# A change to a kernel

A Trainium2 kernel in raw Bass. Each change is traced through the code before it is run; then its result is given, and at the end why.

## The inputs

From the reference program:

~~~python
kernel_name = 'mk_prb_d1_jaxref_r8_275fd1'
~~~

The reference program's inputs, by name, type and shape:

~~~text
L0_attn_x: float32 [2, 1024, 128]
L0_attn_Wq: float32 [128, 1024]
L0_attn_Wk: float32 [128, 1024]
L0_attn_Wv: float32 [128, 1024]
L0_attn_Wproj: float32 [1024, 128]
L0_attn_q_rms_w: float32 [64]
L0_attn_k_rms_w: float32 [64]
L0_attn_omega: float32 [16]
L0_attn_u: float32 [16, 64]
L0_ffn_gate_weight: float32 [32, 128]
L0_ffn_gate_up_proj: float32 [32, 192, 128]
L0_ffn_down_proj: float32 [32, 128, 96]
~~~

## The kernel

This version passes the check below. Parts that the changes do not touch are left out, as marked.

~~~python
import concourse.bass as bass
from concourse import mybir
from contextlib import ExitStack
B, T, C = 2, 1024, 128
H, D = 16, 64
E, TOPK, CAP, F = 32, 8, 128, 96
P = 128
N = B * T
NT = N // P
TB = T // P
NPAIR = B * H // 2
ROW = C + E
NROWS = N + CAP
CH = 512
AUG = 64
MROW = 96
NEG = -1.0e30
K_ID, K_NP, K_SLOT, K_ONES, K_UM, K_SL, K_OWN = 0, 128, 129, 257, 385, 387, 419
# ... lines 19 to 27 left out
STC = []
for _c in range(2):
    for _jb in range(TB):
        _q0 = max(P * _jb, CH * _c)
        if _q0 < CH * (_c + 1):
            STC += [(_jb, _c, _q0, CH * (_c + 1) - _q0, _q0 == P * _jb)]
NC = len(STC)
assert NC == len(MAXC) == 12
ADDED = [_i for _i, _s in enumerate(STC) if _s[0] > 0]
NA = len(ADDED)
RING = 3
HALF_DONE = max(_i for _i, _s in enumerate(STC) if _s[1] == 0)
# ... lines 40 to 53 stand in the diff
def use(name, p):
    k = PLACE[name, p]
    return k % 2, k + 1, k // 2
def wait(eng, sem, value):
    if value > 0:
        eng.wait_ge(sem, value)
def layer(nc, x, w3, wproj, qw, kw, om, u, gwt, gup, dwn, cst, augq, out):
    f32, r32, bf16, u32 = mybir.dt.float32, mybir.dt.float32r, mybir.dt.bfloat16, mybir.dt.uint32
    ALU, ACT, AX = mybir.AluOpType, mybir.ActivationFunctionType, mybir.AxisListType
    ctx = ExitStack()
    with ctx:
        def sb(name, shape, dt=f32):
            return ctx.enter_context(nc.sbuf_tensor(name, shape, dt))
        def sem(name):
            return ctx.enter_context(nc.semaphore(name))
        table = nc.dram_tensor("token_table", [NROWS, ROW], f32).ap()
        total = nc.dram_tensor("residual_and_experts", [NROWS, C], f32).ap()
        K = sb("consts", [P, K_END])
        ident = K[:, K_ID:K_ID + P]
# ... lines 73 to 86 left out
        PRT = sb("probs", [P, 2 * RING * CH])
        PR = PRT[:, :].rearrange("p (i a w) -> p i a w", a=2, w=CH)
        PS = sb("prob_sums", [P, 2, T])
# ... lines 90 to 101 stand in the diff
        HIT = sb("qk_hi", [P, N], r32)
        HI = HIT[:, :].rearrange("p (a t) -> p a t", a=2)
        GT = sb("gate_work", [P, 2, 2 * TB])
# ... lines 105 to 116 stand in the diff
        Y = sb("y", [P, T])
        wp = sb("w_proj", [P, C])
        idxT = sb("slot_token", [P, E], u32)
        idxc = [sb(f"slot_token_pair{i}", [P, 2], u32) for i in range(2)]
        G = [sb(f"gathered{i}", [P, 2, ROW]) for i in range(2)]
# ... lines 122 to 125 left out
        SG = SGP[0:F, :, :]
        YW = sb("expert_rows", [P, 2, C])
        xf = HIT[:, :].bitcast(f32)
        def inside(host, *sizes):
            at = [sum(sizes[:i]) for i in range(len(sizes) + 1)]
            return [host[:, at[i]:at[i + 1]] for i in range(len(sizes))]
        XW, ONES = inside(ACC, NT * ROW, CH)
        XW = XW.rearrange("p (t r) -> p t r", r=ROW)
        prob, repl, chosen = (m.rearrange("p (t e) -> p t e", e=E)
                              for m in inside(HIT[:, :].bitcast(f32), NT * E, NT * E, NT * E))
        CUM = PRT[:, 0:N + CAP]
# ... lines 137 to 147 left out
        SM = ctx.enter_context(nc.psum_tensor("SM", [P, 2, CH], f32))
        ST = ctx.enter_context(nc.psum_tensor("ST", [P, 2, CH], f32))
        AV = ctx.enter_context(nc.psum_tensor("AV", [P, T], f32))
        XB = ctx.enter_context(nc.psum_tensor("XB", [P, 2, CH], f32))
        S = {n: sem(n) for n in (
# ... lines 153 to 156 left out
            "u_psum", "u_ln", "u_ready", "rows_ready", "rows_in", "ones_ready", "bias_zero", "acc_zero", "wts_ready",
            "eps_ready",
            "spare_ready", "spare_free0", "spare_free1",
            "w_hi_ready", "w_lo_ready", "wv_hi_ready", "wv_lo_ready", "raw_ready", "sq_ready", "rs_ln", "rs_ready",
# ... lines 161 to 167 stand in the diff
        block = ctx.enter_context(nc.Block())
        main_in = [S["main_in0"], S["main_in1"]]
        gather_in = [S["gather_in0"], S["gather_in1"]]
        MAIN, CROSS = 2 * 16, 4 * 16
        def batch(s):
            return s // (H // 2)
        def pair(s):
            return s % (H // 2)
        def probs(s, i):
            jb, c, q0, w, _ = STC[i]
            if jb == 0:
                return PS[:, :, q0:q0 + w]
            return PR[:, (NA * s + ADDED.index(i)) % RING, :, 0:w]
        @block.sync
        def _(sp):
            sp.dma_start(X[:, :, :], x.rearrange("(t p) c -> p t c", p=P)).then_inc(S["x_in"], 16)
            for dst, src in ((K[:, :], cst[:, 0:K_END]), (masks, cst[:, K_END:K_ALL]), (rows_f, augq),
                             (qwk[:, 0:1], qw), (qwk[:, 1:2], kw),
                             (omE[:, 0, :], om), (uc[:, 0, :], u), (gw[:, :], gwt)):
                sp.dma_start(dst, src).then_inc(S["const_in"], 16)
            def load_w(p):
                if p < NPAIR:
# ... lines 190 to 200 stand in the diff
                sp.wait_ge(S["hi_ready"], 2 * p + 2)
                for a in range(2):
                    for t in (1, 0):
                        sp.dma_start((QM, KM)[t][b][0:D, a, :].bitcast(f32), HI[D * a:D * a + D, t, :].bitcast(f32)
                                     ).then_inc(main_in[a], 16)
                for t in (1, 0):
                    for a in range(2):
                        sp.dma_start((QX, KX)[t][b][D * (1 - t):D * (2 - t), a, :].bitcast(f32),
                                     HI[D * a:D * a + D, t, :].bitcast(f32)).then_inc(S["cross_hi_in"], 16)
                for t in (1, 0):
                    sp.wait_ge(S[("lo_q_ready", "lo_k_ready")[t]], p + 1)
# ... lines 212 to 229 left out
            for b in range(2):
                for a in range(2):
                    sp.dma_start(QM[b][AUG:MROW, a, :].bitcast(f32), rows[0:MROW - AUG, :].bitcast(f32)
                                 ).then_inc(S["rows_in"], 16)
                    sp.dma_start(KM[b][MROW:MROW + 1, a, :].bitcast(f32),
                                 rows[MROW - AUG:MROW - AUG + 1, :].bitcast(f32)).then_inc(S["rows_in"], 16)
            sp.wait_ge(S["wts_ready"], 1)
            sp.dma_start(table[0:N, :].rearrange("(t p) c -> p t c", p=P), XW[:, :, :]).then_inc(S["table_out"], 16)
            spread(0)
            load_w(2)
            load_wv(1)
            for s in range(NPAIR):
                if s + 1 < NPAIR:
# ... lines 243 to 249 stand in the diff
            sp.wait_ge(S["scatter_done"], 32 * NPAIR)
            sp.dma_start(res, total[0:N, :].rearrange("(t p) c -> p t c", p=P)).then_inc(S["res_in"], 16)
            for g in range(4):
                sp.wait_ge(S["final_ready"], g + 1)
                sp.dma_start(out[g * CH:(g + 1) * CH, :].rearrange("(t p) c -> p t c", p=P),
                             fin[:, 4 * g:4 * g + 4, :]).then_inc(S["out_out"], 16)
            sp.wait_ge(S["out_out"], 64)
            sp.wait_ge(S["table_out"], 32)
            sp.wait_ge(S["total_out"], 32)
        @block.tensor
        def _(pe):
            mm = nc.tensor.matmul
            def mm3(o, whi, wlo, xhi, xlo):
                mm(o, wlo, xhi, start=True, stop=False)
                mm(o, whi, xlo, start=False, stop=False)
                return mm(o, whi, xhi, start=False, stop=True)
            taken = [0]
            def spare(name, p):
                bank, ready, earlier = use(name, p)
                taken[0] += 1
                assert ready == taken[0], (name, p)
                wait(pe, spare_free[bank], earlier)
                return XB[:, bank, :]
            def project(p, t):
                pe.wait_ge(S["w_hi_ready"], p + 1)
                pe.wait_ge(S["w_lo_ready"], p + 1)
                for c in range(2):
# ... lines 277 to 310 stand in the diff
                if g % NC == 0:
                    pe.wait_ge(main_in[a], MAIN * (p + 1))
                if g == 0:
                    pe.wait_ge(S["bias_rows_0"], 2 * (p + 1))
                    pe.wait_ge(S["bias_rows_1"], 2 * (p + 1))
                wait(pe, S["max_taken"], 2 * NC * p + g - 1)
# ... lines 317 to 325 stand in the diff
                wait(pe, S["probs_ready"], 2 * NC * s + 2 * i + a - 1)
                o = ST[:, a, 0:w]
                keys = slice(jb * P, (jb + 1) * P)
                mm(o, KX[b][:, a, keys], QX[b][:, a, q0:q0 + w], start=True, stop=False)
                last = mm(o, KM[b][0:MROW + 1, a, keys], QM[b][0:MROW + 1, a, q0:q0 + w], start=False, stop=not diag)
                if not diag:
                    last.then_inc(S["scores"], 1)
                elif a == 1:
                    for h in range(2):
                        mm(ST[:, h, 0:P], ident_b, mask_kq, start=False, stop=True).then_inc(S["scores"], 1)
            def values_product(s, i):
# ... lines 337 to 348 stand in the diff
                o = spare(f"sum{c}", s)
                pe.wait_ge(S["sums_added"], NA * s + (HALF_ADDED if c == 0 else NA))
                for a in range(2):
                    last = mm(o[D * a:D * a + D, :], ones_col[:, :], PS[:, a, c * CH:(c + 1) * CH], start=True, stop=True)
                last.then_inc(S["spare_ready"], 1)
            def moe_step(s, step):
                b = s % 2
                if step == 2:
                    pe.wait_ge(gather_in[b], 32 * (s // 2 + 1))
                    o = spare("mx", s)
                    for e in range(2):
                        last = nc.tensor.transpose(o[:, e * P:(e + 1) * P], G[b][:, e, 0:C], ident)
                    last.then_inc(S["spare_ready"], 1)
                elif step == 6:
                    pe.wait_ge(S["xg_ready"], s + 1)
                    pe.wait_ge(S["we_in"], 32 * (s + 1))
                    o = spare("mgu", s)
                    for gu in range(2):
                        for e in range(2):
                            at = gu * 2 * CAP + e * CAP
# ... lines 369 to 375 stand in the diff
                        last = mm(o[:, e * C:(e + 1) * C], SG[:, 2, e * CAP:(e + 1) * CAP], wdn[b][:, e, :],
                                  start=True, stop=True)
                    last.then_inc(S["spare_ready"], 1)
            def project_out(p):
                pe.wait_ge(S["y_ready"], 2 * p + 2)
                pe.wait_ge(S["wp_in"], 16 * (p + 1))
                for c in range(2):
                    o = spare(f"pr{c}", p)
                    mm(o, wp[:, :], Y[:, c * CH:(c + 1) * CH], start=True, stop=True).then_inc(S["spare_ready"], 1)
# ... lines 385 to 387 left out
            for g in range(4):
                pe.wait_ge(S["xn_ready"], g + 1)
                wait(pe, S["xt_copied"], g - 1)
                for j in range(4):
                    last = nc.tensor.transpose(ST[:, g % 2, j * P:(j + 1) * P], XW[:, 4 * g + j, 0:C], ident)
                last.then_inc(S["xt_psum"], 1)
            for t in range(NT):
                if t % 4 == 0:
                    pe.wait_ge(S["xt_copied"], t // 4 + 1)
                last = mm(SM[:, 0, t * E:(t + 1) * E], xf[:, t * P:(t + 1) * P], gw[:, :], start=True, stop=True)
# ... lines 398 to 407 left out
            for g in range(4):
                o = (ST, SM)[g // 2][:, g % 2, :]
                for j in range(4):
                    last = mm(o[:, j * P:(j + 1) * P],
# ... lines 412 to 418 stand in the diff
            for g in range(6):
                max_chunk(0, g)
            project(1, 1)
# ... lines 422 to 424 left out
            head_norm(1, 1)
            for g in range(12, 18):
                max_chunk(0, g)
# ... lines 428 to 437 stand in the diff
                nxt, prep = s + 1 < NPAIR, s + 2 < NPAIR
                for i in range(NC):
                    if i == 0:
                        pe.wait_ge(S["mrow_in"], 16 * (s + 1))
                        pe.wait_ge(S["cross_hi_in"], CROSS * (s + 1))
                        pe.wait_ge(S["cross_lo_in"], CROSS * (s + 1))
                    maxima = MAXIMA.get(i, ()) if nxt else ()
# ... lines 445 to 453 stand in the diff
                        values_product(s - 1, NC - 1)
                    if maxima:
                        max_chunk(s + 1, maxima[-2 if len(maxima) == 4 else 1])
                    if i == 0 and nxt:
                        bias_rows(s + 1)
                    if i == 1 and prep:
                        project(s + 2, 0)
                    if i == 2 and s > 0:
# ... lines 462 to 471 stand in the diff
                        moe_step(s, i)
# ... lines 473 to 488 stand in the diff
            row_sums(NPAIR - 1, 1)
            project_out(NPAIR - 1)
            pe.wait_ge(S["proj_added"], 2 * NPAIR)
            for g in range(4):
                o = spare("ft", g)
                for j in range(4):
                    t = 4 * g + j
                    last = nc.tensor.transpose(o[:, j * P:(j + 1) * P], acc[:, t * P:(t + 1) * P], ident)
                last.then_inc(S["spare_ready"], 1)
        @block.scalar
        def _(act):
            fn = nc.scalar.activation
            def taken(name, p):
                bank, ready, _ = use(name, p)
                act.wait_ge(S["spare_ready"], ready)
                return XB[:, bank, :], spare_free[bank]
            def split_weights(p):
                act.wait_ge(S["w_in"], 16 * (p + 1))
# ... lines 507 to 516 stand in the diff
                if t == 1 and p > 0:
                    act.wait_ge(S["spare_ready"], use("gate", p - 1)[1])
                for c in range(2):
                    o, free = taken(f"{'qk'[t]}{c}", p)
                    fn(RAW[:, t, c * CH:(c + 1) * CH], o, ACT.Copy).then_inc(S["raw_ready"], 1)
                    act.wait_ge(S["raw_ready"], 4 * p + 2 * (1 - t) + c + 1)
                    act.sem_inc(free, 1)
            def square(p, t):
                fn(SQ[:, t, :], RAW[:, t, :], ACT.Square).then_inc(S["sq_ready"], 1)
            def inverse_rms(p, t):
                done = 4 * p + 2 * (1 - t)
                for c in range(2):
                    o, _ = taken(f"n{'qk'[t]}{c}", p)
# ... lines 530 to 532 left out
            def round_off(p, t):
                act.wait_ge(S["qk_ready"], 4 * p + 2 * (2 - t))
                for a in range(2):
                    wait(act, main_in[a], MAIN * p)
                wait(act, S["cross_hi_in"], CROSS * p)
                fn(HI[:, t, :], RAW[:, t, :], ACT.Copy).then_inc(S["hi_ready"], 1)
            def softplus(p):
                o, _ = taken("gate", p)
                fn(GT[:, 0, :], o[:, 0:2 * TB], ACT.Abs).then_inc(S["gate_abs"], 1)
                act.wait_ge(S["gate_abs"], p + 1)
                fn(GT[:, 1, :], GT[:, 0, :], ACT.Exp, scale=-1.0).then_inc(S["gate_exp"], 1)
                act.wait_ge(S["gate_exp"], p + 1)
# ... lines 545 to 562 stand in the diff
            def inverse_sums(s, c):
                o, free = taken(f"sum{c}", s)
                wait(act, S["y_ready"], 2 * s - 1 + c)
                half = RL[:, c * CH:(c + 1) * CH]
                fn(half, o, ACT.Ln).then_inc(S["sum_ln"], 1)
                act.wait_ge(S["sum_ln"], 2 * s + c + 1)
                act.sem_inc(free, 1)
                fn(half, half, ACT.Exp, scale=-1.0).then_inc(S["sum_inv"], 1)
            def take_gathered(s):
                o, free = taken("mx", s)
# ... lines 573 to 575 left out
            def silu(s):
                bank, ready, _ = use("mgu", s)
# ... lines 578 to 583 left out
            def exponentials(s, i):
                jb, c, _, w, _ = STC[i]
# ... lines 586 to 633 left out
            split_weights(2)
            inverse_rms(1, 1)
# ... lines 636 to 644 stand in the diff
            act.wait_ge(S["total_out"], 32)
            for s in range(NPAIR):
                nxt, prep = s + 1 < NPAIR, s + 2 < NPAIR
                for i in range(NC):
# ... lines 649 to 655 left out
                    if i == 2 and s > 0:
                        inverse_sums(s - 1, 1)
                    if i == 2:
                        take_gathered(s)
                    if i == 3 and prep:
# ... lines 661 to 666 stand in the diff
                        silu(s)
                    if i == 7 and prep:
# ... lines 669 to 682 stand in the diff
            inverse_sums(NPAIR - 1, 1)
        @block.vector
        def _(dve):
            v = nc.vector
            def taken(name, p):
                bank, ready, _ = use(name, p)
# ... lines 689 to 695 stand in the diff
                GS = 4
                dve.wait_ge(S["gate_ln"], p + 1)
                bank = use("gate", p)[0]
                logit, g, g_slope, g_pos = (XB[:, bank, 2 * TB * k:2 * TB * (k + 1)] for k in range(4))
                v.scalar_tensor_tensor(g, logit, 0.0, GT[:, 0, :], op0=ALU.max, op1=ALU.add).then_inc(S["gs"], 1)
                dve.wait_ge(S["gs"], step(1))
                g3 = g_slope.rearrange("p (j a) -> p j a", a=2)
                j3 = g_pos.rearrange("p (j a) -> p j a", a=2)
                v.tensor_tensor(g3, g.rearrange("p (j a) -> p j a", a=2),
                                omE[:, 0, 2 * p:2 * p + 2].unsqueeze(1).to_broadcast([P, TB, 2]), ALU.mult
                                ).then_inc(S["gs"], 1)
                dve.wait_ge(S["gs"], step(2))
# ... lines 708 to 719 stand in the diff
            def scale(p, t):
                for c in range(2):
                    bank = use(f"n{'qk'[t]}{c}", p)[0]
                    done = 4 * p + 2 * (1 - t) + c + 1
                    half = RAW[:, t, c * CH:(c + 1) * CH]
                    dve.wait_ge(S["rs_ready"], done)
                    v.scalar_tensor_tensor(half, half, qwk[:, 2 - t:3 - t], XB[:, bank, :],
                                           op0=ALU.mult, op1=ALU.mult).then_inc(S["qk_ready"], 1)
                    dve.wait_ge(S["qk_ready"], done)
# ... lines 729 to 746 stand in the diff
                ib, j0, w, diag = MAXC[i]
                o = mcol[:, TB * a + ib:TB * a + ib + 1] if ib < 4 else mx[:, a, ib - 4, j0 // CH:j0 // CH + 1]
                if g == 0:
# ... lines 750 to 756 stand in the diff
                if i == NC - 1:
                    dve.wait_ge(S["max_taken"], 2 * NC * p + g + 1)
                    v.tensor_reduce(mcol[:, TB * a + 4:TB * a + 8], mx[:, a, :, :], axis=AX.X, op=ALU.max
                                    ).then_inc(S["max_ready"], 1)
            def normalise(s, c):
                dve.wait_ge(S["sum_inv"], 2 * s + c + 1)
                dve.wait_ge(S["pv_done"], NC * s + (HALF_DONE + 1 if c == 0 else NC))
                wait(dve, S["proj_added"], 2 * s)
                half = slice(c * CH, (c + 1) * CH)
                v.tensor_tensor(Y[:, half], AV[:, half], RL[:, half], ALU.mult).then_inc(S["y_ready"], 1)
            def add_projection(p):
                for c in range(2):
                    o, free = taken(f"pr{c}", p)
# ... lines 770 to 773 left out
            def add(s, i):
                jb, c, q0, w, _ = STC[i]
# ... lines 776 to 782 left out
            def expert_hidden(s):
                bank, ready, _ = use("mgu", s)
# ... lines 785 to 792 left out
            def expert_rows(s):
                o, free = taken("meo", s)
                wait(dve, S["scatter_done"], 32 * s)
                for e in range(2):
                    last = v.tensor_scalar(YW[:, e, :], o[:, e * C:(e + 1) * C],
                                           G[s % 2][:, e, 2 * s + C + e:2 * s + C + e + 1], None, ALU.mult)
                last.then_inc(S["yw_ready"], 1)
                dve.wait_ge(S["yw_ready"], s + 1)
                dve.sem_inc(free, 1)
# ... lines 802 to 824 left out
            for t in range(NT):
                last = v.tensor_scalar(XW[:, t, 0:C], X[:, t, :], mv[:, t, 0:1], rs[:, 1, t:t + 1],
# ... lines 827 to 850 left out
            def choose():
# ... lines 852 to 861 left out
                for g in range(4):
                    last = v.tensor_copy(selr[:, :, g, :], chosen)
# ... lines 864 to 879 left out
            def find_slots(h):
                last = v.max_index(idx[:, 8 * h:8 * h + 8], own_slot_no[:, 8 * h:8 * h + 8], CUM)
# ... lines 882 to 890 left out
            dve.wait_ge(S["bias_zero"], 1)
# ... lines 892 to 897 left out
                max_chunk(0, g)
            scale(1, 1)
# ... lines 900 to 908 stand in the diff
                nxt, prep = s + 1 < NPAIR, s + 2 < NPAIR
                for i in range(NC):
                    maxima = MAXIMA.get(i, ()) if nxt else ()
                    for g in maxima[0:1]:
                        max_chunk(s + 1, g)
                    if i == 6 and prep:
                        scale(s + 2, 1)
                    if i == 8 and prep:
                        scale(s + 2, 0)
                    for g in maxima[1:2]:
                        max_chunk(s + 1, g)
                    if i == 0 and nxt:
                        take_bias(s + 1)
                    if i == 3 and prep:
# ... lines 923 to 950 stand in the diff
            for g in range(4):
                o, free = taken("ft", g)
# ... lines 953 to 955 left out
                dve.sem_inc(free, 1)
        @block.gpsimd
        def _(pool):
            g_ = nc.gpsimd
            g_.memset(ZR[:, :], 0.0).then_inc(S["zero_ready"], 1)
            g_.memset(eps[:, :], 1e-5).then_inc(S["eps_ready"], 2)
            g_.memset(ones_col[:, :], 1.0).then_inc(S["ones_ready"], 1)
# ... lines 963 to 969 stand in the diff
                                ).then_inc(S["w_lo_ready"], 1)
            def split_values(p):
                pool.wait_ge(S["wv_hi_ready"], p + 1)
                g_.tensor_tensor(vl[:, :], vraw[:, :], vh[:, :].bitcast(f32), ALU.subtract
                                ).then_inc(S["wv_lo_ready"], 1)
            def low(p, t):
                pool.wait_ge(S["hi_ready"], 2 * p + 2 - t)
                wait(pool, S["cross_lo_in"], CROSS * p)
# ... lines 978 to 997 left out
            def add(s, i):
                jb, c, q0, w, _ = STC[i]
# ... lines 1000 to 1020 left out
            for s in range(NPAIR):
                for i in range(NC):
# ... lines 1023 to 1028 left out
                    if i == 4 and s + 1 < NPAIR:
                        gather(s + 1)
                    if i == 4 and s + 3 < NPAIR:
# ... lines 1032 to 1039 stand in the diff
_INPUTS = ("x", "w3", "wproj", "qw", "kw", "om", "u", "gwt", "gup", "dwn", "cst", "augq")
def _constants(np):
    p, q = np.arange(P)[:, None], np.arange(P)[None, :]
    k = np.zeros((P, K_ALL), np.float32)
    k[:, K_ID:K_ID + P] = p == q
    k[:, K_MR:K_MR + P] = np.where(q > p, NEG, 0.0)
# ... lines 1046 to 1090 left out
~~~

## The check

Each version is built for the chip and then run in the instruction-level simulator with its race detector on. The run must end, and the outputs must be finite and agree with the reference within bounds. A version can fail by a data race, a semaphore race, a deadlock, NaN or inf, wrong values, a read of memory that it has not written, or a refusal by the build. The simulator fills memory that was never written with NaN and refuses most reads of bytes that still belong to an earlier tile.

## Change 1, to the kernel above

~~~diff
--- before.py
+++ after.py
@@ -40,14 +40,15 @@
 HALF_ADDED = sum(_i <= HALF_DONE for _i in ADDED)
 MAXIMA = {2: range(0, 2), 3: range(2, 4), 4: range(4, 8), 5: range(8, 12), 6: range(12, 16), 7: range(16, 20),
           8: range(20, 24)}
-PREP = ["k0", "k1", "q0", "q1", "nk0", "nk1", "nq0", "nq1", "gate"]
-PERIOD = [("aug0", 1), ("aug1", 1), ("q0", 2), ("q1", 2), ("sum1", -1), ("mx", 0), ("v0", 1), ("pr0", -1), ("pr1", -1),
-          ("nk0", 2), ("nk1", 2), ("mgu", 0), ("nq0", 2), ("nq1", 2), ("gate", 2), ("v1", 1), ("mrow", 1), ("meo", 0),
-          ("sum0", 0), ("k0", 3), ("k1", 3)]
-ORDER = [(_n, 0) for _n in PREP + ["aug0", "aug1"]] + [(_n, 1) for _n in PREP[:-1]]
-ORDER += [("mrow", 0), ("v0", 0), ("v1", 0), ("gate", 1), ("k0", 2), ("k1", 2)]
+PREP = ["k0", "k1", "q0", "q1", "nk0", "nk1", "nq0", "nq1"]
+PERIOD = [("aug", 1), ("q0", 2), ("q1", 2), ("sum1", -1), ("mx", 0), ("va", 0), ("pr0", -1), ("pr1", -1), ("sum0", 0),
+          ("nk0", 2), ("nk1", 2), ("mgu", 0), ("nq0", 2), ("nq1", 2), ("meo", 0), ("gate", 2), ("vb", 0), ("k0", 3),
+          ("k1", 3)]
+USES = {"gate": NPAIR + 1, "va": NPAIR - 2, "vb": NPAIR - 2}
+ORDER = [(_n, 0) for _n in PREP + ["gate", "aug"]] + [(_n, 1) for _n in PREP + ["gate"]]
+ORDER += [("va", -2), ("vb", -2), ("va", -1), ("vb", -1), ("k0", 2), ("k1", 2)]
 for _s in range(NPAIR):
-    ORDER += [(_n, _s + _d) for _n, _d in PERIOD if 0 <= _s + _d < NPAIR]
+    ORDER += [(_n, _s + _d) for _n, _d in PERIOD if 0 <= _s + _d < USES.get(_n, NPAIR)]
 ORDER += [("sum1", NPAIR - 1), ("pr0", NPAIR - 1), ("pr1", NPAIR - 1)] + [("ft", _g) for _g in range(4)]
 PLACE = {_u: _k for _k, _u in enumerate(ORDER)}
 assert len(PLACE) == len(ORDER)
@@ -90,12 +91,14 @@
         X = PRT[:, 0:N].rearrange("p (t c) -> p t c", c=C)
         ACC = sb("attn_out_T", [P, 4 * T])
         acc = ACC[:, 0:N]
-        R = ACC[:, 3 * T:4 * T].rearrange("p (j r) -> p j r", r=P)
+        RT = sb("bias_columns", [P, TB * 64])
+        R = RT[:, :].rearrange("p (j r) -> p j r", r=P)
+        R4 = RT[:, :].rearrange("p (t a r) -> p t a r", a=2, r=32)
         xh, xl = sb("xn_hi", [P, N], r32), sb("xn_lo", [P, N], r32)
         wraw = sb("w_raw", [P, 2 * P])
         wh, wl = sb("w_hi", [P, 2 * P], r32), sb("w_lo", [P, 2 * P], r32)
-        vraw = sb("wv_raw", [P, P])
-        vh, vl = sb("wv_hi", [P, P], r32), sb("wv_lo", [P, P], r32)
+        vraw = sb("wv_raw", [P, 2 * P])
+        vh, vl = sb("wv_hi", [P, 2 * P], r32), sb("wv_lo", [P, 2 * P], r32)
         RAW = sb("qk", [P, 2, T])
         SQ = sb("qk_sq", [P, 2, T])
         LO = sb("qk_lo", [P, 2, T])
@@ -105,12 +108,12 @@
         QM, KM = ([sb(f"{n}{i}", [P, 2, T], r32) for i in range(2)] for n in ("QM", "KM"))
         XX = [sb(f"cross{i}", [P, 2, 2, T], r32) for i in range(2)]
         QX, KX = ([XX[i][:, k, :, :] for i in range(2)] for k in range(2))
-        V = [sb(f"v{i}", [P, TB, 2, D]) for i in range(2)]
+        V = [m.rearrange("p (k t a d) -> p k t a d", k=2, a=2, d=D)
+             for m in (sb("values", [P, 2 * T])[:, :], ACC[:, 2 * T:4 * T])]
         ones_col = sb("ones_columns", [P, D])
         mx = sb("row_max_halves", [P, 2, 4, 2])
         mcol = sb("row_max", [P, 2 * TB])
         causal = sb("causal_of_max", [P, CH])
-        biased = sb("causal_scores", [P, 2, CH], bf16)
         mrow = sb("minus_max_row", [2 * TB, P], r32)
         RLT = sb("inverse_sums", [P, T], r32)
         RL = RLT[:, :].bitcast(f32)
@@ -161,7 +164,7 @@
             "qk_ready", "hi_ready", "lo_k_ready", "lo_q_ready", "main_in0", "main_in1", "cross_hi_in", "cross_lo_in",
             "v_ready", "u2_ready", "gate_abs", "gate_exp", "gate_ln", "gs", "causal_ready",
             "bias_ready", "bias_rows_0", "bias_rows_1",
-            "max_scores", "max_taken", "max_ready", "mrow_ready", "mrow_in", "scores", "probs_ready",
+            "max_scores", "max_taken", "max_ready", "mrow_psum", "mrow_ready", "mrow_in", "scores", "probs_ready",
             "pv_done", "sums_added", "sum_ln", "sum_inv", "y_ready", "proj_added",
             "idxc_ready", "xg_ready", "sg_exp", "sg", "h_ready", "yw_ready", "scatter_done", "final_ready", "res_in")}
         spare_free = [S["spare_free0"], S["spare_free1"]]
@@ -190,11 +193,13 @@
                     wait(sp, S["w_hi_ready"], p)
                     wait(sp, S["w_lo_ready"], p)
                     sp.dma_start(wraw[:, :], w3[pair(p), :, 0:2 * P]).then_inc(S["w_in"], 16)
-            def load_wv(p):
-                if p < NPAIR:
-                    wait(sp, S["wv_hi_ready"], p)
-                    wait(sp, S["wv_lo_ready"], p)
-                    sp.dma_start(vraw[:, :], w3[pair(p), :, 2 * P:3 * P]).then_inc(S["wv_in"], 16)
+            def load_wv(m):
+                if 2 * m < NPAIR:
+                    wait(sp, S["wv_hi_ready"], m)
+                    wait(sp, S["wv_lo_ready"], m)
+                    for k in range(2):
+                        sp.dma_start(vraw[:, k * P:(k + 1) * P], w3[pair(2 * m + k), :, 2 * P:3 * P]
+                                     ).then_inc(S["wv_in"], 16)
             def spread(p):
                 b = p % 2
                 wait(sp, S["scores"], 2 * NC * (p - 1))
@@ -243,7 +248,8 @@
                     spread(s + 1)
                 load_w(s + 3)
                 load_experts(s)
-                load_wv(s + 2)
+                if s % 2 == 1:
+                    load_wv((s + 3) // 2)
                 if s >= 1:
                     sp.wait_ge(S["spare_ready"], use("pr1", s - 1)[1])
                 sp.dma_start(wp[:, :], wproj[pair(s), :, :]).then_inc(S["wp_in"], 16)
@@ -277,34 +283,37 @@
                     o = spare(f"{'qk'[t]}{c}", p)
                     w, tokens = slice(t * P, (t + 1) * P), slice(batch(p) * T + c * CH, batch(p) * T + (c + 1) * CH)
                     mm3(o, wh[:, w], wl[:, w], xh[:, tokens], xl[:, tokens]).then_inc(S["spare_ready"], 1)
-            def values(p, c):
-                if c == 0:
-                    pe.wait_ge(S["wv_hi_ready"], p + 1)
-                    pe.wait_ge(S["wv_lo_ready"], p + 1)
-                o = spare(f"v{c}", p)
-                for j in range(4):
-                    at = batch(p) * T + c * CH + j * P
-                    last = mm3(o[:, j * P:(j + 1) * P], xh[:, at:at + P], xl[:, at:at + P], vh[:, :], vl[:, :])
+            def values(s, h):
+                m = s // 2 + 1
+                if s % 2 == 0 and h == 0:
+                    pe.wait_ge(S["wv_hi_ready"], m + 1)
+                    pe.wait_ge(S["wv_lo_ready"], m + 1)
+                o = spare(("va", "vb")[h], s)
+                for j in range(2):
+                    at = batch(2 * m) * T + (4 * (s % 2) + 2 * h + j) * P
+                    last = mm3(o[:, 2 * j * P:2 * (j + 1) * P], xh[:, at:at + P], xl[:, at:at + P], vh[:, :], vl[:, :])
                 last.then_inc(S["spare_ready"], 1)
             def head_norm(p, t):
                 pe.wait_ge(S["sq_ready"], 2 * p + 2 - t)
                 for c in range(2):
                     o = spare(f"n{'qk'[t]}{c}", p)
                     mm(o, blk_ones, SQ[:, t, c * CH:(c + 1) * CH], start=True, stop=True).then_inc(S["spare_ready"], 1)
-            def gate(p):
-                pe.wait_ge(S["qk_ready"], 4 * p + 2)
-                pe.wait_ge(S["u2_ready"], p + 1)
-                o = spare("gate", p)
-                for j in range(TB):
+            def gate(p, blocks):
+                if blocks[0] == 0:
+                    pe.wait_ge(S["qk_ready"], 4 * p + 2)
+                    pe.wait_ge(S["u2_ready"], p + 1)
+                    spare("gate", p)
+                o = XB[:, use("gate", p)[0], :]
+                for j in blocks:
                     last = mm(o[:, 2 * j:2 * j + 2], RAW[:, 1, j * P:(j + 1) * P], U2[:, :], start=True, stop=True)
-                last.then_inc(S["spare_ready"], 1)
+                if blocks[-1] == TB - 1:
+                    last.then_inc(S["spare_ready"], 1)
             def bias_rows(p):
                 pe.wait_ge(S["bias_ready"], p + 1)
-                for c in range(2):
-                    o = spare(f"aug{c}", p)
-                    for j in range(4):
-                        last = nc.tensor.transpose(o[:, j * P:(j + 1) * P], R[:, 4 * c + j, :], ident)
-                    last.then_inc(S["spare_ready"], 1)
+                o = spare("aug", p)
+                for j in range(TB // 2):
+                    last = nc.tensor.transpose(o[:, j * P:(j + 1) * P], R[:, j, :], ident)
+                last.then_inc(S["spare_ready"], 1)
             def max_chunk(p, g):
                 b, a = p % 2, g // NC
                 ib, j0, w, _ = MAXC[g % NC]
@@ -317,9 +326,12 @@
                 mm(SM[:, g % 2, 0:w], QM[b][0:MROW, a, ib * P:(ib + 1) * P], KM[b][0:MROW, a, j0:j0 + w],
                    start=True, stop=True).then_inc(S["max_scores"], 1)
             def max_row(p):
-                o = spare("mrow", p)
                 pe.wait_ge(S["max_ready"], 2 * (p + 1))
-                nc.tensor.transpose(o[0:2 * TB, 0:P], mcol[:, :], ident).then_inc(S["spare_ready"], 1)
+                if p + 1 == NPAIR:
+                    spare("gate", p + 1)
+                o = XB[:, use("gate", p + 1)[0], :]
+                last = nc.tensor.transpose(o[0:2 * TB, P:2 * P], mcol[:, :], ident)
+                last.then_inc(S["spare_ready" if p + 1 == NPAIR else "mrow_psum"], 1)
             def score_chunk(s, a, i):
                 b = s % 2
                 jb, c, q0, w, diag = STC[i]
@@ -337,12 +349,12 @@
                 b = s % 2
                 jb, c, q0, w, _ = STC[i]
                 if i == 0:
-                    pe.wait_ge(S["v_ready"], 2 * (s + 1))
+                    pe.wait_ge(S["v_ready"], 4 * (s // 2 + 1))
                 if jb == 0:
                     wait(pe, S["y_ready"], 2 * s - 1 + c)
                 pe.wait_ge(S["probs_ready"], 2 * NC * s + 2 * i + 2)
                 for a in range(2):
-                    last = mm(AV[D * a:D * a + D, q0:q0 + w], V[b][:, jb, a, :], probs(s, i)[:, a, :],
+                    last = mm(AV[D * a:D * a + D, q0:q0 + w], V[s // 2 % 2][:, s % 2, jb, a, :], probs(s, i)[:, a, :],
                               start=(jb == 0), stop=(jb == 4 * c + 3))
                 last.then_inc(S["pv_done"], 1)
             def row_sums(s, c):
@@ -369,7 +381,7 @@
                             last = mm(o[0:F, at:at + CAP], wgu[b][:, e, gu * F:(gu + 1) * F],
                                       XG[:, e * CAP:(e + 1) * CAP], start=True, stop=True)
                     last.then_inc(S["spare_ready"], 1)
-                elif step == 10:
+                elif step == 8:
                     pe.wait_ge(S["h_ready"], s + 1)
                     o = spare("meo", s)
                     for e in range(2):
@@ -412,7 +424,7 @@
                               selr[:, 4 * g + j, :, :].rearrange("p g e -> p (g e)"), ident_b,
                               start=True, stop=True)
                 last.then_inc(S["selT_psum"], 1)
-            gate(0)
+            gate(0, range(TB))
             bias_rows(0)
             pe.wait_ge(S["selT_done"], 4)
             pe.wait_ge(S["rows_in"], 16 * 8)
@@ -428,10 +440,11 @@
             head_norm(1, 0)
             for g in range(18, 24):
                 max_chunk(0, g)
+            gate(1, range(TB))
             max_row(0)
-            values(0, 0)
-            values(0, 1)
-            gate(1)
+            for k in (-2, -1):
+                values(k, 0)
+                values(k, 1)
             project(2, 1)
             pe.wait_ge(S["ones_ready"], 1)
             for s in range(NPAIR):
@@ -445,9 +458,15 @@
                     score_chunk(s, 0, i)
                     if len(maxima) == 4:
                         max_chunk(s + 1, maxima[0])
+                    if i == 8:
+                        moe_step(s, i)
+                    if i == 9 and prep:
+                        gate(s + 2, range(6, 8))
                     score_chunk(s, 1, i)
                     if maxima:
                         max_chunk(s + 1, maxima[-3 if len(maxima) == 4 else 0])
+                    if i == 8 and prep:
+                        gate(s + 2, range(0, 3))
                     if i > 0:
                         values_product(s, i - 1)
                     elif s > 0:
@@ -462,10 +481,12 @@
                         row_sums(s - 1, 1)
                     if i == 2:
                         moe_step(s, i)
-                    if i == 3 and nxt:
-                        values(s + 1, 0)
+                    if i == 3 and prep:
+                        values(s, 0)
                     if i == 4 and s > 0:
                         project_out(s - 1)
+                    if i == 4:
+                        row_sums(s, 0)
                     if i == 5 and prep:
                         head_norm(s + 2, 1)
                     if i == 6:
@@ -473,16 +494,13 @@
                     if i == 7 and prep:
                         head_norm(s + 2, 0)
                     if i == 8 and prep:
-                        gate(s + 2)
+                        gate(s + 2, range(3, 6))
                     if len(maxima) == 4:
                         max_chunk(s + 1, maxima[3])
                     if i == 9 and nxt:
-                        values(s + 1, 1)
-                    if i == 10 and nxt:
                         max_row(s + 1)
-                    if i == 10:
-                        moe_step(s, i)
-                        row_sums(s, 0)
+                    if i == 9 and prep:
+                        values(s, 1)
                     if i == 11 and s + 3 < NPAIR:
                         project(s + 3, 1)
             values_product(NPAIR - 1, NC - 1)
@@ -507,10 +525,10 @@
                 if p > 0:
                     act.wait_ge(S["spare_ready"], use("q1", p - 1)[1])
                 fn(wh[:, :], wraw[:, :], ACT.Copy).then_inc(S["w_hi_ready"], 1)
-            def split_values(p):
-                act.wait_ge(S["wv_in"], 16 * (p + 1))
-                if p > 0:
-                    act.wait_ge(S["spare_ready"], use("v1", p - 1)[1])
+            def split_values(m):
+                act.wait_ge(S["wv_in"], 32 * (m + 1))
+                if m > 0:
+                    act.wait_ge(S["spare_ready"], use("vb", 2 * m - 3)[1])
                 fn(vh[:, :], vraw[:, :], ACT.Copy).then_inc(S["wv_hi_ready"], 1)
             def take_projection(p, t):
                 wait(act, S[("lo_q_ready", "lo_k_ready")[t]], p)
@@ -545,18 +563,20 @@
                 fn(GT[:, 0, :], GT[:, 1, :], ACT.Ln, bias=1.0).then_inc(S["gate_ln"], 1)
             def take_bias(p):
                 wait(act, S["scores"], 2 * NC * (p - 1))
-                o, free = taken("aug0", p)
+                o, _ = taken("aug", p)
                 for a in range(2):
-                    fn(KM[p % 2][AUG:AUG + 32, a, 0:CH], o[AUG + 32 * a:AUG + 32 * a + 32, :],
-                       ACT.Copy).then_inc(S["bias_rows_0"], 1)
-                act.wait_ge(S["bias_rows_0"], 2 * p + 2)
-                act.sem_inc(free, 1)
+                    rows_of = KM[p % 2][AUG:AUG + 32, a, :].rearrange("r (j e q) -> r e j q", e=2, q=P)
+                    fn(rows_of[:, 0, :, :], o[32 * a:32 * a + 32, :].rearrange("r (j q) -> r j q", q=P), ACT.Copy
+                       ).then_inc(S["bias_rows_0"], 1)
             def max_row(p):
-                o, free = taken("mrow", p)
+                if p + 1 == NPAIR:
+                    o, _ = taken("gate", p + 1)
+                else:
+                    o = XB[:, use("gate", p + 1)[0], :]
+                    act.wait_ge(S["mrow_psum"], p + 1)
                 wait(act, S["mrow_in"], 16 * p)
-                fn(mrow[:, :], o[0:2 * TB, 0:P], ACT.Copy, scale=-1.0).then_inc(S["mrow_ready"], 1)
+                fn(mrow[:, :], o[0:2 * TB, P:2 * P], ACT.Copy, scale=-1.0).then_inc(S["mrow_ready"], 1)
                 act.wait_ge(S["mrow_ready"], p + 1)
-                act.sem_inc(free, 1)
                 wait(act, S["scores"], 2 * NC * (p - 1))
                 act.dma_start(QM[p % 2][MROW:MROW + 1, :, :].rearrange("o a (k q) -> o (a k) q", q=P).bitcast(f32),
                               mrow[:, :].bitcast(f32)).then_inc(S["mrow_in"], 16)
@@ -636,9 +656,9 @@
             inverse_rms(1, 0)
             act.wait_ge(S["rows_in"], 16 * 8)
             round_off(1, 1)
+            softplus(1)
             max_row(0)
             round_off(1, 0)
-            softplus(1)
             split_values(1)
             take_projection(2, 1)
             square(2, 1)
@@ -661,6 +681,8 @@
                         square(s + 2, 0)
                     if i == 3 and s + 3 < NPAIR:
                         split_weights(s + 3)
+                    if i == 4:
+                        inverse_sums(s, 0)
                     if i == 5 and prep:
                         inverse_rms(s + 2, 1)
                     if i == 6:
@@ -669,14 +691,13 @@
                         round_off(s + 2, 1)
                         inverse_rms(s + 2, 0)
                     if i == 8 and prep:
+                        round_off(s + 2, 0)
+                    if i == 9 and nxt:
+                        max_row(s + 1)
+                    if i == 9 and prep:
                         softplus(s + 2)
-                        round_off(s + 2, 0)
-                    if i == 10 and nxt:
-                        max_row(s + 1)
-                    if i == 10:
-                        inverse_sums(s, 0)
-                    if i == 10 and prep:
-                        split_values(s + 2)
+                    if i == 10 and s % 2 == 1 and prep:
+                        split_values((s + 3) // 2)
                     if i == 11 and s + 3 < NPAIR:
                         take_projection(s + 3, 1)
                         square(s + 3, 1)
@@ -689,7 +710,7 @@
                 dve.wait_ge(S["spare_ready"], ready)
                 return XB[:, bank, :], spare_free[bank]
             def diag(row0):
-                return bass.AP(ACC[:, :].tensor, 3 * T + AUG + row0, [[4 * T, P], [P + 1, TB], [32, 2]])
+                return bass.AP(RT[:, :].tensor, row0, [[TB * 64, P], [65, TB], [32, 2]])
             def gate_bias(p):
                 def step(k):
                     return GS * p + k
@@ -708,12 +729,12 @@
                 v.tensor_scalar(g_pos, g_slope, neg_p, None, ALU.mult).then_inc(S["gs"], 1)
                 v.tensor_copy(diag(0).bitcast(r32), g3)
                 dve.wait_ge(S["gs"], step(3))
-                Rv = R[:, :, AUG:AUG + 64].rearrange("p j (a r) -> p j a r", a=2)
-                v.tensor_copy(Rv[:, :, :, 16].bitcast(r32), j3).then_inc(S["gs"], 1)
+                v.tensor_copy(R4[:, :, :, 16].bitcast(r32), j3).then_inc(S["gs"], 1)
                 dve.wait_ge(S["gs"], step(4))
                 v.tensor_tensor(diag(8), g3, diag(0), ALU.subtract)
-                v.tensor_tensor(Rv[:, :, :, 17], j3, Rv[:, :, :, 16], ALU.subtract).then_inc(S["bias_ready"], 1)
+                v.tensor_tensor(R4[:, :, :, 17], j3, R4[:, :, :, 16], ALU.subtract).then_inc(S["bias_ready"], 1)
                 dve.wait_ge(S["bias_ready"], p + 1)
+                wait(dve, S["mrow_ready"], p)
                 dve.sem_inc(spare_free[bank], 1)
             def gate_vector(p):
                 v.tensor_scalar(U2[:, :], head_of, uc[:, 0, p:p + 1], None, ALU.mult).then_inc(S["u2_ready"], 1)
@@ -729,18 +750,21 @@
                     dve.sem_inc(spare_free[bank], 1)
             def take_bias(p):
                 wait(dve, S["scores"], 2 * NC * (p - 1))
-                o, free = taken("aug1", p)
+                o, free = taken("aug", p)
                 for a in range(2):
-                    v.tensor_copy(KM[p % 2][AUG:AUG + 32, a, CH:T], o[AUG + 32 * a:AUG + 32 * a + 32, :]
-                                  ).then_inc(S["bias_rows_1"], 1)
+                    rows_of = KM[p % 2][AUG:AUG + 32, a, :].rearrange("r (j e q) -> r e j q", e=2, q=P)
+                    v.tensor_copy(rows_of[:, 1, :, :], o[D + 32 * a:D + 32 * a + 32, :].rearrange(
+                        "r (j q) -> r j q", q=P)).then_inc(S["bias_rows_1"], 1)
+                dve.wait_ge(S["bias_rows_0"], 2 * p + 2)
                 dve.wait_ge(S["bias_rows_1"], 2 * p + 2)
                 dve.sem_inc(free, 1)
-            def take_values(p, c):
-                o, free = taken(f"v{c}", p)
-                wait(dve, S["pv_done"], NC * (p - 1))
-                v.tensor_copy(V[p % 2][:, 4 * c:4 * c + 4, :, :], o.rearrange("p (j a d) -> p j a d", j=4, a=2)
-                              ).then_inc(S["v_ready"], 1)
-                dve.wait_ge(S["v_ready"], 2 * p + c + 1)
+            def take_values(s, h):
+                m, at = s // 2 + 1, 4 * (s % 2) + 2 * h
+                o, free = taken(("va", "vb")[h], s)
+                wait(dve, S["pv_done"], 2 * NC * (m - 1))
+                v.tensor_copy(V[m % 2][:, :, at:at + 2, :, :].rearrange("p k t a d -> p k t (a d)"),
+                              o.rearrange("p (t k x) -> p k t x", t=2, k=2)).then_inc(S["v_ready"], 1)
+                dve.wait_ge(S["v_ready"], 2 * s + h + 5)
                 dve.sem_inc(free, 1)
             def max_chunk(p, g):
                 a, i = g // NC, g % NC
@@ -750,7 +774,7 @@
                     wait(dve, S["mrow_ready"], p)
                 dve.wait_ge(S["max_scores"], 2 * NC * p + g + 1)
                 if diag:
-                    v.tensor_tensor_reduce(biased[:, g % 2, 0:w], SM[:, g % 2, 0:w], causal[:, CH - w:CH], 1.0, NEG,
+                    v.tensor_tensor_reduce(SM[:, g % 2, 0:w], SM[:, g % 2, 0:w], causal[:, CH - w:CH], 1.0, NEG,
                                            ALU.add, ALU.max, o).then_inc(S["max_taken"], 1)
                 else:
                     v.tensor_reduce(o, SM[:, g % 2, 0:w], axis=AX.X, op=ALU.max).then_inc(S["max_taken"], 1)
@@ -900,9 +924,10 @@
             for g in range(18, 24):
                 max_chunk(0, g)
             scale(1, 0)
-            take_values(0, 0)
-            take_values(0, 1)
             gate_bias(1)
+            for k in (-2, -1):
+                take_values(k, 0)
+                take_values(k, 1)
             find_slots(2)
             find_slots(3)
             for s in range(NPAIR):
@@ -923,28 +948,28 @@
                         gate_vector(s + 2)
                     if i == 3 and s > 0:
                         normalise(s - 1, 1)
-                    if i == 3 and nxt:
-                        take_values(s + 1, 0)
+                    if i == 3 and prep:
+                        if s == 0:
+                            dve.wait_ge(S["acc_zero"], 1)
+                        take_values(s, 0)
                     if i == 7:
                         expert_hidden(s)
                     for g in maxima[2:3]:
                         max_chunk(s + 1, g)
                     if i == 4 and s > 0:
-                        if s == 1:
-                            dve.wait_ge(S["acc_zero"], 1)
                         add_projection(s - 1)
+                    if i == 5:
+                        normalise(s, 0)
                     for g in maxima[3:]:
                         max_chunk(s + 1, g)
                     if i in ADDED and i <= HALF_DONE:
                         add(s, i)
+                    if i == 9:
+                        expert_rows(s)
                     if i == 9 and prep:
+                        take_values(s, 1)
+                    if i == 10 and prep:
                         gate_bias(s + 2)
-                    if i == 9 and nxt:
-                        take_values(s + 1, 1)
-                    if i == 10:
-                        expert_rows(s)
-                    if i == 11:
-                        normalise(s, 0)
             normalise(NPAIR - 1, 1)
             add_projection(NPAIR - 1)
             dve.wait_ge(S["res_in"], 16)
@@ -963,7 +988,7 @@
             pool.wait_ge(S["const_in"], 16 * 8)
             g_.tensor_copy(rows[:, :], rows_f).then_inc(S["rows_ready"], 1)
             pool.wait_ge(S["rows_ready"], 1)
-            g_.memset(R, 0.0).then_inc(S["bias_zero"], 1)
+            g_.memset(RT[:, :], 0.0).then_inc(S["bias_zero"], 1)
             def split_weights(p):
                 pool.wait_ge(S["w_hi_ready"], p + 1)
                 g_.tensor_tensor(wl[:, :], wraw[:, :], wh[:, :].bitcast(f32), ALU.subtract
@@ -1032,8 +1057,8 @@
                         split_weights(s + 3)
                     if i in (7, 9) and s + 2 < NPAIR:
                         low(s + 2, (9 - i) // 2)
-                    if i == 11 and s + 2 < NPAIR:
-                        split_values(s + 2)
+                    if i == 11 and s % 2 == 1 and s + 2 < NPAIR:
+                        split_values((s + 3) // 2)
             scatter(NPAIR - 1, 0)
             scatter(NPAIR - 1, 1)
             pool.wait_ge(S["scatter_done"], 32 * NPAIR)
~~~

### Trace

1. Hunks in order.
- ORDER/PERIOD: `mrow` leaves the XB ring; `aug0/aug1` become `aug`; `v0/v1` become `va/vb`; `gate` gets `NPAIR + 1` uses.
- SBUF: R moves to its own `bias_columns` [P, 512]; `wv_raw`, `wv_hi`, `wv_lo` double; V becomes one new buffer plus the `ACC[:, 2*T:4*T]` half; `biased` goes.
- Semaphores: `mrow_psum` is added.
- sync: `load_wv(m)` loads two pairs per call.
- PE: `values`, `gate` in pieces, `bias_rows` in one bank, `max_row` inside the gate bank, `values_product` indices, and a new loop placement.
- ACT: `split_values(m)`, `take_bias`, `max_row`, prologue order, loop placement.
- DVE: `diag`, `gate_bias`, `take_bias`, `take_values`, `max_chunk` writing SM in place, loop placement.
- Pool: memset of RT; `split_values` on odd s.

2. Ring order on PE. B=2, H=16 give NPAIR=16. The prologue calls `gate(0)`, `bias_rows(0)`, the projections and norms of pair 1, `gate(1)`, `values(-2..-1)`, then `project(2, 1)`. ORDER gives gate 0, aug 0, PREP 1, gate 1, va/vb -2, va/vb -1, k0/k1 2. These agree. In the loop the takes are aug (i=0), q (1), sum1 and mx (2), va (3), pr and sum0 (4), nk (5), mgu (6), nq (7), meo then gate (8), vb (9), k (11), as in PERIOD. At s=14 `prep` is false, and `max_row(15)` at i=9 takes `spare("gate", 16)`. 16 < 17 admits it, after meo 14. The assert on `ready == taken[0]` holds.

3. Frees. `use` returns `k // 2` as the number of earlier uses of the same bank, and `wait(pe, spare_free[bank], earlier)` asks for one free from each. Who frees each changed use?
- aug p: DVE `take_bias`, after both `bias_rows_0` and `bias_rows_1`; once.
- va/vb: DVE `take_values`; once.
- gate 0..15: `dve.sem_inc(spare_free[bank], 1)` in `gate_bias(p)`; p=0 and 1 in the prologue, 2..15 from `if i == 10 and prep: gate_bias(s + 2)` for s=0..13.
- gate 16: taken on PE by `max_row(15)`. Its reader is ACT: `o, _ = taken("gate", p + 1)`. The free semaphore is dropped into `_`, and the old `act.sem_inc(free, 1)` is deleted. The rest of that function is printed and holds no other increment. `gate_bias(16)` would need s=14 with `prep`, that is 16 < 16, which is false.
So is gate 16 freed by nobody? The printed parts contain no free for it, and the unchanged left-out lines come from a version without a gate 16, with one free per use.

4. Consequence. Let gate 16 have index k. At s=14 no `vb` follows (14 < 14 is false), nor k0/k1 17. At s=15 there is no aug 16 and no q 17, so k+1 is `sum1` 14 and k+2 is `mx` 15. `mx` 15 sits in the same bank and asks for `(k + 2) // 2 = k // 2 + 1` frees. The earlier uses before gate 16 give `k // 2`; the one more must come from gate 16. PE reaches `moe_step(15, 2)` at i=2, issues `spare("mx", 15)` and waits without end. Later frees on that bank all follow later PE work, so nothing can fill the count. ACT then waits in `take_gathered(15)` for `spare_ready`, and DVE and sync follow. This is a hang on every schedule that gets there.

5. The gate bank shared with the row maximum. In the loop at i=9 ACT runs `max_row(s + 1)`, waiting `mrow_psum`, before `softplus(s + 2)`. The softplus read therefore follows the PE transpose, and `gate_bias` follows `gate_ln`. In the prologue ACT runs `softplus(1)` first, waiting only on gate 1's `spare_ready`. PE's `max_row(0)` waits only for `max_ready` 2. Is the Abs read ordered with the transpose? No printed wait does it. The bytes differ (columns 0:16 against 128:256), but the bank and quadrant 0 are common, and the Trainium skill's PSUM page says different engines meeting in one bank and quadrant collide even at different columns. Whether they meet depends on time: the transpose must wait for DVE to take chunk 23 and reduce it, while Abs may start when the eight gate matmuls end. A possible conflict, not a certain one.

6. `take_bias`. ACT reads partitions 0..63 and DVE reads 64..127 of one aug bank: different quadrants, which the same PSUM page allows. The transpose of `R[:, j, :]` covers token blocks 2j and 2j+1 with 64 columns each; partitions 0:64 give even blocks and 64:128 odd ones, matching `rows_of[:, 0]` and `[:, 1]`. `diag` steps 65 per block: 64 for the block plus one for the diagonal row. It closes.

7. Values. m=0 uses the new buffer, m=1 the ACC half. `take_values(0, 0)` writes ACC at s=0 after `acc_zero`, and `wait(pv_done, 0)` is void. `XW` and `ONES` also overlay ACC; XW is NT*ROW = 16*160 = 2560 columns, reaching past 2*T = 2048. Its table DMA finishes before `acc_zero` only if the left-out pool lines order it; those lines are not printed. `v_ready` at 2s+h+5 gives 1..4 for s=-2,-1, and PE asks 4*(s//2+1): 4 for s=0,1, 8 for s=2,3. It agrees. Reuse for m=2 waits `pv_done` 24, which is the end of pair 1, m=0's last reader.

8. `split_values(m)`, m ≥ 1, waits `vb` index 2m-3: -1 for m=1, 1 for m=2. These are the last readers of the previous weights. `wv_in` at 32(m+1) matches two DMAs. At s=13 it calls m=8 only if 15 < 16: `(13+3)//2` = 8 with `prep` true. Does `load_wv(8)` load? `2*8 < 16` is false.

9. Correcting the last trip in step 8: `prep` for s=13 is `s + 2 < 16`, so 15 < 16 is true and `split_values(8)` is called. It waits `wv_in` 288, while loads m=0..7 give 256. ACT stalls there at s=13, i=10, so the `wv_hi_ready` 9 that Pool's `split_values(8)` at i=11 asks for never comes. Checking the index: s=11 gives m=7, the last real group (pairs 14 and 15); s=13 gives m=8, with no load. This hang comes earlier than the one in step 4.

10. Effect of step 9. ACT cannot go on to the probabilities of s=13, i=11, and PE then waits on `probs_ready`. No other printed increment of `wv_in` exists; `load_wv` is the only loader. The stall needs no particular timing.

11. Ranking. Two waits can never be met: `wv_in` 288 on ACT at s=13, and the missing gate 16 free at s=15. Both are certain. The prologue bank overlap of step 5 is earlier but only possible. The forecast is a deadlock, met first at `act.wait_ge(S["wv_in"], 32 * (m + 1))` with m=8.

Verdict before the run: it deadlocks (chance of passing: 3 in 100).

### Result

The version failed with a data race.

~~~text
PsumBankConflict: PSUM bank conflict (core 0): Activation READ(XB) and the earlier PE WRITE(XB) both use PSUM bank 6, partitions 0-31, and nothing orders them: the earlier instruction is PE instruction #126 and engine Activation is only synchronized with PE instructions through #125.
Prior Instruction I-719 :  PE Matmult wait:S[max_ready]>=2 out=[dt.float32@XB_set+128:[[1024, 16], [1, 128]]] in=[dt.float32@consts_set:[[451, 128], [1, 128]], dt.float32@row_max_set:[[16, 128], [1, 16]]] start_tensor_calc=True stop_tensor_calc=True is_transpose=True tile_size=(128, 32) tile_position=(0, 0)  update:S[mrow_psum]++1
Current Instruction I-5127 : ACT Activation wait:S[spare_ready]>=19 out=[dt.float32@gate_work_set:[[32, 128], [1, 16]]] in=[dt.float32@XB_set:[[1024, 128], [1, 16]], 0, 1, 0] func=ActivationFunctionType.Abs  update:S[gate_abs]++1
~~~

## Trying a fix

Step 5 found it: PE #126 is `max_row(0)`'s transpose, I-5127 the Abs of `softplus(1)`, whose `spare_ready` 19 reaches only gate 1. ACT must take `mrow_psum` first, as in the loop. Steps 3, 4 and 9 name two waits without a supplier; those are mended too.

~~~diff
--- before.py
+++ after.py
@@ -571,5 +571,5 @@
             def max_row(p):
                 if p + 1 == NPAIR:
-                    o, _ = taken("gate", p + 1)
+                    o, free = taken("gate", p + 1)
                 else:
                     o = XB[:, use("gate", p + 1)[0], :]
@@ -578,4 +578,6 @@
                 fn(mrow[:, :], o[0:2 * TB, P:2 * P], ACT.Copy, scale=-1.0).then_inc(S["mrow_ready"], 1)
                 act.wait_ge(S["mrow_ready"], p + 1)
+                if p + 1 == NPAIR:
+                    act.sem_inc(free, 1)
                 wait(act, S["scores"], 2 * NC * (p - 1))
                 act.dma_start(QM[p % 2][MROW:MROW + 1, :, :].rearrange("o a (k q) -> o (a k) q", q=P).bitcast(f32),
@@ -657,6 +659,6 @@
             act.wait_ge(S["rows_in"], 16 * 8)
             round_off(1, 1)
+            max_row(0)
             softplus(1)
-            max_row(0)
             round_off(1, 0)
             split_values(1)
@@ -697,5 +699,5 @@
                     if i == 9 and prep:
                         softplus(s + 2)
-                    if i == 10 and s % 2 == 1 and prep:
+                    if i == 10 and s % 2 == 1 and s + 3 < NPAIR:
                         split_values((s + 3) // 2)
                     if i == 11 and s + 3 < NPAIR:
@@ -1058,5 +1060,5 @@
                     if i in (7, 9) and s + 2 < NPAIR:
                         low(s + 2, (9 - i) // 2)
-                    if i == 11 and s % 2 == 1 and s + 2 < NPAIR:
+                    if i == 11 and s % 2 == 1 and s + 3 < NPAIR:
                         split_values((s + 3) // 2)
             scatter(NPAIR - 1, 0)
~~~

The wait for `mrow_psum` 1 now stands before the Abs, so the transpose is complete; `max_ready` 2 does not need `softplus(1)`, so no cycle arises. Gate 16 gets its one free and the value splits stop at m=7, matching `wv_in` 256. The main risk is a fault hidden until now, likely around ACC, whose `acc_zero` ordering rests on left-out lines. Chance of passing: 77 in 100.

The patched version passed the check.

The run confirms the patched version as a whole; it was not run on a chip. The swap cures the race by giving Abs the missing order, though Abs of `softplus(1)` now waits for the row maximum. With `softplus(1)` left before `max_row(0)` on ACT, a PE wait for `bias_ready` 2 before the transpose would order the pair the other way; added to the swap it would deadlock. The free and both `s + 3 < NPAIR` guards follow from the counts, but no run tested them alone. The `acc_zero` risk rested on left-out lines.

## Why change 1 failed

The deciding rule is on the Trainium skill's PSUM page: a PE write and a ScalarE read that meet in one bank and quadrant collide, whatever their columns. Before the change `mrow` had its own ring entry, and `spare` waited for the bank's earlier users to free it. A run of the failing version on the chip would meet the collision whenever the two overlap in time.

The trace in hindsight. Step 5 found the pair but closed with "A possible conflict, not a certain one", and step 11 put the hang first. That took overlap in time as the test. The check runs a race detector, and the message rejects a lack of ordering. Step 5 had itself written "No printed wait does it", and both calls stand in the prologue, before the loop reaches s=13. That was enough to forecast the data race.

The counts recheck. At s=13 `split_values(8)` waits for `wv_in` 288 while eight loads of 32 give 256. Gate 16 has no free, so `mx` 15 would wait for ever at s=15. Both hangs follow from the printed code, but no run showed them, since the race came first.

To carry over. When a result is moved into a PSUM bank and quadrant that another engine reads or writes, check at each call site, prologue included, that waits order the two accesses, even at other columns. An unordered pair early in the program is reported before a certain hang in a later loop trip.
